# Bilinear products of all embedding field pairs, feeding a three-layer MLP

A Trainium2 kernel in raw Bass, and a series of changes to it. Each change is traced through the code, then its result is given.

The Pool engine gathers embedding rows of fields 4 to 31 into `emb`, while fields 0 to 3 are fetched by one-hot matmuls on PE from table blocks parked in `tbl`, the tail columns of `emb`. Couples of two gathered fields are transposed on PE; all couples are split by the scalar and vector engines into a high and a low part, and spread by the sync queue's DMAs into `q`; the pair kernels come in 16 chunks through `raw`, are split the same way with `khi`, and are spread into `r` or `rdiag`. In 128 steps `contract` fills a two-bank PSUM tile, `multiply` on the vector engine multiplies it by `et`, and `sum_pairs` reduces the products with `sel` into the `ACC` bank, from which `take_pairs` copies them to `pij`. The tail runs the MLP on `pij` with the folded weights `wc`. Every cross-engine order is a hand-written semaphore count, and slots of `raw`, `khi`, `r`, `q` and `prod` are reused once the matching count is reached.

## The inputs

The reference program's inputs, by name, type and shape:

~~~text
dense_ctx: float32 [512, 16]
ids: int32 [512, 32]
tbl_0: float32 [1000, 64]
tbl_1: float32 [1000, 64]
tbl_2: float32 [1000, 64]
tbl_3: float32 [1250, 64]
tbl_4: float32 [12500, 64]
tbl_5: float32 [1000, 64]
tbl_6: float32 [1250, 64]
tbl_7: float32 [125000, 64]
tbl_8: float32 [12500, 64]
tbl_9: float32 [1250, 64]
tbl_10: float32 [1250, 64]
tbl_11: float32 [1250, 64]
tbl_12: float32 [1250, 64]
tbl_13: float32 [12500, 64]
tbl_14: float32 [1000, 64]
tbl_15: float32 [125000, 64]
tbl_16: float32 [125000, 64]
tbl_17: float32 [1250, 64]
tbl_18: float32 [1000, 64]
tbl_19: float32 [1250, 64]
tbl_20: float32 [12500, 64]
tbl_21: float32 [12500, 64]
tbl_22: float32 [12500, 64]
tbl_23: float32 [1250, 64]
tbl_24: float32 [1250, 64]
tbl_25: float32 [1000, 64]
tbl_26: float32 [12500, 64]
tbl_27: float32 [1250, 64]
tbl_28: float32 [1250, 64]
tbl_29: float32 [1000, 64]
tbl_30: float32 [1250, 64]
tbl_31: float32 [1250, 64]
W_top1: float32 [272, 512]
b_top1: float32 [512]
W_top2: float32 [512, 256]
b_top2: float32 [256]
W_top3: float32 [256, 1]
L0_rec_kernel: float32 [64, 496, 64]
L0_rec_W: float32 [256, 496]
L0_rec_b: float32 [256]
~~~

## The kernel

This version passes the check below.

~~~python
from contextlib import ExitStack
import numpy as np
import concourse.bass as bass
from concourse import mybir
F32 = mybir.dt.float32
F32R = mybir.dt.float32r
I32 = mybir.dt.int32
U32 = mybir.dt.uint32
ALU = mybir.AluOpType
ACT = mybir.ActivationFunctionType
P = 128
BATCH = 512
BT = BATCH // P
FIELDS = 32
D = 64
COUPLES = FIELDS // 2
PAIRS = FIELDS * (FIELDS - 1) // 2
D1 = 256
DENSE = 16
H1 = 512
H2 = 256
GROUPS = COUPLES * (COUPLES - 1) // 2
GROUP_COLS = 4 * D
CHUNK_GROUPS = 8
CHUNK_COLS = CHUNK_GROUPS * GROUP_COLS
HALF_COLS = CHUNK_COLS // 2
GROUP_CHUNKS = GROUPS // CHUNK_GROUPS
DIAG = GROUP_CHUNKS
ORDER = (0, 2, 3, 4, 1) + tuple(range(5, COUPLES))
LOOKUP_PLACES = (0, 4)
LOOKED_UP = len(LOOKUP_PLACES)
LOOKUP_ROWS = (1000, 1000, 1000, 1250)
LOOKUP_PARTS = 125
LOOKUP_MAX = max(LOOKUP_ROWS) // LOOKUP_PARTS
T_SLOTS = 3
PROD_SLOTS = 4
Q_SLOTS = 3
S_SLOTS = 2
R_SLOTS = 3
ONEHOT_SLOTS = 8
RAW_SLOTS = 3
HI_SLOTS = 2
STRIP = 32
FILL_TILES = 64
FILLS = 4
def make_plan():
    steps, first = [], {}
    for n in range(COUPLES):
        first[n] = len(steps)
        block = [("group", m, n) for m in range(n)]
        if n % 2:
            block.insert(1 if n == 1 else 0, ("diag", n - 1, n))
        steps += block
    group_step = [k for k, s in enumerate(steps) if s[0] == "group"]
    last_use = {}
    for k, (kind, m, n) in enumerate(steps):
        last_use[n] = k
        if kind == "diag":
            last_use[m] = k
    couples_at = {k: [] for k in range(len(steps))}
    late_couples_at = {k: [] for k in range(len(steps))}
    for n in range(COUPLES):
        at = 0 if n < 3 else 2 if n < 5 else first[n] - (6 if n < 8 else 8 if n == 8 else 10)
        couples_at[at].append(n)
        late_couples_at[at + (1 if n > 7 else 0)].append(n)
    order = [0, DIAG] + list(range(1, GROUP_CHUNKS))
    chunks_at = {k: [] for k in range(len(steps))}
    late_chunks_at = {k: [] for k in range(len(steps))}
    for c in order:
        at = 0 if c in (0, DIAG) else max(group_step[c * CHUNK_GROUPS] - (11 if c < R_SLOTS else 14), 1)
        chunks_at[at].append(c)
        late_chunks_at[at + 3 if at else 0].append(c)
    return steps, group_step, last_use, couples_at, late_couples_at, chunks_at, late_chunks_at, order
(STEPS, GROUP_STEP, LAST_USE, COUPLES_AT, LATE_COUPLES_AT, CHUNKS_AT, LATE_CHUNKS_AT,
 CHUNK_ORDER) = make_plan()
N_STEPS = len(STEPS)
BATCHES = N_STEPS // 2
FILL_BATCHES = FILL_TILES // 4
LAG = 3
def lookup_rows():
    part = np.arange(LOOKUP_PARTS)[:, None]
    return np.concatenate([part * (v // LOOKUP_PARTS) + np.arange(v // LOOKUP_PARTS)
                           for v in LOOKUP_ROWS], axis=1).astype(np.float32)
def fields_of(place):
    return 2 * ORDER[place], 2 * ORDER[place] + 1
def pair_index(i, j):
    i, j = min(i, j), max(i, j)
    return i * FIELDS - i * (i + 1) // 2 + j - i - 1
def chunk_pairs():
    return [(i, j) for kind, m, n in STEPS if kind == "group" for j in fields_of(n) for i in fields_of(m)]
def diag_pairs():
    return [pair_index(*fields_of(m)) for m in range(COUPLES)]
def slot_pairs():
    rows = [PAIRS] * (FILLS * P)
    for k, (kind, m, n) in enumerate(STEPS):
        for jj in range(2):
            tile = 2 * k + jj
            row = tile // FILL_TILES * P + STRIP * (tile % 4) + 2 * (tile % FILL_TILES // 4)
            if kind == "group":
                for half in range(2):
                    rows[row + half] = pair_index(fields_of(m)[half], fields_of(n)[jj])
            else:
                rows[row] = pair_index(*fields_of((m, n)[jj]))
    return rows
def build(nc, ids, ids_t, row_numbers, tables, k_chunks, w_slots, b_pair, w1, b1, w2, b2, w3, dense_t, out):
    with ExitStack() as ctx:
        def sb(name, shape, dt=F32):
            return ctx.enter_context(nc.sbuf_tensor(name, shape, dt))
        def sem(name):
            return ctx.enter_context(nc.semaphore(name))
        ids_sb = sb("ids_sb", [P, FIELDS, BT], I32)
        emb = sb("emb", [P, BT, FIELDS * D])
        et = sb("et", [P, COUPLES, BATCH])
        split = sb("split", [P, S_SLOTS, 2, BATCH], F32R)
        q = sb("q", [P, Q_SLOTS, 2, 2, BATCH], F32R)
        raw = sb("raw", [P, RAW_SLOTS, HALF_COLS])
        khi = sb("khi", [P, HI_SLOTS, HALF_COLS], F32R)
        r = sb("r", [P, R_SLOTS, CHUNK_COLS], F32R)
        rdiag = sb("rdiag", [P, CHUNK_COLS], F32R)
        row_of = sb("row_of", [LOOKUP_PARTS, sum(LOOKUP_ROWS) // LOOKUP_PARTS])
        prod = sb("prod", [P, PROD_SLOTS, 2, BATCH])
        pij = sb("pij", [P, FILLS, BATCH])
        ident = sb("ident", [P, P])
        sel = sb("sel", [P, 2 * STRIP - 2])
        w_sb = sb("w_sb", [P, 2, FILLS * P])
        bp_sb = sb("bp_sb", [P, 2])
        w1_sb = sb("w1_sb", [P, 2, H1])
        w1d_sb = sb("w1d_sb", [DENSE, H1])
        b1_sb = sb("b1_sb", [P, H1 // P])
        w2_sb = sb("w2_sb", [P, H1 // P, H2])
        b2_sb = sb("b2_sb", [P, H2 // P])
        w3_sb = sb("w3_sb", [P, H2 // P])
        dense_sb = sb("dense_sb", [DENSE, BATCH])
        wc = sb("wc", [P, FILLS, H1])
        bc = sb("bc", [P, H1 // P])
        y_sb = sb("y_sb", [1, BATCH])
        tbl = emb[0:LOOKUP_PARTS, :, (FIELDS - LOOKUP_MAX) * D:]
        onehot = et[0:LOOKUP_PARTS, COUPLES - ONEHOT_SLOTS:, :]
        ids_all = pij[0:LOOKUP_PARTS, :, :].bitcast(I32)
        h1 = emb[:, 0, :].rearrange("p (m b) -> p m b", b=BATCH)
        h2 = emb[:, 1, 0:2 * BATCH].rearrange("p (m b) -> p m b", b=BATCH)
        ps = ctx.enter_context(nc.psum_tensor("ps", [P, 8, BATCH], F32))
        def t_tile(k):
            s = k % T_SLOTS
            return ps[:, 2 * s:2 * s + 2, :]
        ACC, TP = 6, 7
        COUPLE_BANK = [ACC if n in LOOKUP_PLACES else TP for n in range(COUPLES)]
        H1_BANK = (4, 5, 0, 1)
        H2_BANK = (2, 3)
        ids_loaded = sem("ids_loaded")
        weights_loaded = sem("weights_loaded")
        mlp_loaded = sem("mlp_loaded")
        gathered = [sem(f"gathered{c}") for c in range(COUPLES)]
        raw_loaded = [sem(f"raw_loaded{s}") for s in range(RAW_SLOTS)]
        r_spread = [sem(f"r_spread{s}") for s in range(R_SLOTS)]
        diag_spread = sem("diag_spread")
        q_spread = [sem(f"q_spread{s}") for s in range(Q_SLOTS)]
        lookup_loaded = [sem(f"lookup_loaded{m}") for m in range(LOOKED_UP)]
        onehot_ready = sem("onehot_ready")
        onehot_used = sem("onehot_used")
        consts_zeroed = sem("consts_zeroed")
        ident_ready = sem("ident_ready")
        sel_ready = sem("sel_ready")
        wc_summed = sem("wc_summed")
        wc_ready = sem("wc_ready")
        bc_summed = sem("bc_summed")
        bc_ready = sem("bc_ready")
        transposed = sem("transposed")
        et_ready = sem("et_ready")
        q_hi_ready = sem("q_hi_ready")
        q_lo_ready = sem("q_lo_ready")
        k_hi_ready = sem("k_hi_ready")
        k_lo_ready = sem("k_lo_ready")
        t_ready = sem("t_ready")
        prod_ready = sem("prod_ready")
        pairs_summed = sem("pairs_summed")
        pij_ready = sem("pij_ready")
        h1_summed = sem("h1_summed")
        h1_ready = [sem(f"h1_ready{m}") for m in range(H1 // P)]
        h2_summed = sem("h2_summed")
        h2_ready = [sem(f"h2_ready{m}") for m in range(H2 // P)]
        y_summed = sem("y_summed")
        y_ready = sem("y_ready")
        stored = sem("stored")
        place = {c: s for s, c in enumerate(CHUNK_ORDER)}
        def wait_chunk_spread(eng, c):
            if c == DIAG:
                eng.wait_ge(diag_spread, 64)
            else:
                eng.wait_ge(r_spread[c % R_SLOTS], 64 * (c // R_SLOTS + 1))
        def wait_q_spread(eng, n):
            eng.wait_ge(q_spread[n % Q_SLOTS], 64 * (n // Q_SLOTS + 1))
        def lookup_blocks(m):
            blocks = [v // LOOKUP_PARTS for v in LOOKUP_ROWS]
            return [(f, c, sum(blocks[:f]) + c) for c in range(LOOKUP_MAX) for f in (2 * m, 2 * m + 1)
                    if c < blocks[f]]
        lookup_order = [x for m in range(LOOKED_UP) for x in lookup_blocks(m)]
        block = ctx.enter_context(nc.Block())
        @block.sync
        def _(sp):
            def load_chunk(s):
                if s >= RAW_SLOTS:
                    wait_chunk_spread(sp, CHUNK_ORDER[s - RAW_SLOTS])
                sp.dma_start(raw[:, s % RAW_SLOTS, :], k_chunks[CHUNK_ORDER[s]]).then_inc(
                    raw_loaded[s % RAW_SLOTS], 16)
            def load_lookup(m):
                sp.dma_start(ids_all[:, 2 * m:2 * m + 2, :],
                             ids_t[2 * m:2 * m + 2, :].unsqueeze(0).broadcast_to([LOOKUP_PARTS, 2, BATCH])
                             ).then_inc(lookup_loaded[m], 16)
                if m == 0:
                    sp.dma_start(row_of[:, :], row_numbers).then_inc(lookup_loaded[m], 16)
                for f in (2 * m, 2 * m + 1):
                    sp.dma_start(tbl[:, f, 0:LOOKUP_ROWS[f] // LOOKUP_PARTS * D],
                                 tables[f].rearrange("(p c) d -> p (c d)", p=LOOKUP_PARTS)
                                 ).then_inc(lookup_loaded[m], 16)
            def spread_chunk(c):
                s = place[c]
                sp.wait_ge(k_lo_ready, s + 1)
                if c != DIAG and c >= R_SLOTS:
                    sp.wait_ge(t_ready, GROUP_STEP[(c - R_SLOTS + 1) * CHUNK_GROUPS - 1] + 1)
                dst = rdiag[:, :] if c == DIAG else r[:, c % R_SLOTS, :]
                done = diag_spread if c == DIAG else r_spread[c % R_SLOTS]
                for row, src in ((0, khi[:, s % HI_SLOTS, :].bitcast(F32)), (D, raw[:, s % RAW_SLOTS, :])):
                    for half in range(2):
                        sp.dma_start(dst[row:row + D, half * HALF_COLS:(half + 1) * HALF_COLS].bitcast(F32),
                                     src[half * D:(half + 1) * D, :]).then_inc(done, 16)
            def spread_couple(n):
                sp.wait_ge(q_lo_ready, n + 1)
                if n >= Q_SLOTS:
                    sp.wait_ge(t_ready, LAST_USE[n - Q_SLOTS] + 1)
                for field in range(2):
                    for half in range(2):
                        sp.dma_start(
                            q[half * D:(half + 1) * D, n % Q_SLOTS, field, :, :].bitcast(F32),
                            split[field * D:(field + 1) * D, n % S_SLOTS, :, :].bitcast(F32),
                        ).then_inc(q_spread[n % Q_SLOTS], 16)
            sp.dma_start(ids_sb[:, :, :], ids).then_inc(ids_loaded, 16)
            load_lookup(0)
            load_chunk(0)
            sp.dma_start(w1_sb[:, :, :], w1[0:D1, :].rearrange("(o p) m -> p o m", p=P)).then_inc(weights_loaded, 16)
            sp.dma_start(bp_sb[:, :], b_pair).then_inc(weights_loaded, 16)
            sp.dma_start(b1_sb[:, :], b1).then_inc(weights_loaded, 16)
            sp.dma_start(w_sb[:, :, :], w_slots).then_inc(weights_loaded, 16)
            spread_chunk(CHUNK_ORDER[0])
            sp.wait_ge(gathered[ORDER[1]], 16 * 2 * BT)
            load_chunk(1)
            load_lookup(1)
            spread_couple(0)
            spread_couple(1)
            load_chunk(2)
            spread_chunk(DIAG)
            sp.dma_start(w1d_sb[:, :], w1[D1:D1 + DENSE, :]).then_inc(mlp_loaded, 16)
            sp.dma_start(dense_sb[:, :], dense_t).then_inc(mlp_loaded, 16)
            sp.dma_start(b2_sb[:, :], b2).then_inc(mlp_loaded, 16)
            sp.dma_start(w3_sb[:, :], w3).then_inc(mlp_loaded, 16)
            for k in range(N_STEPS):
                for n in LATE_COUPLES_AT[k]:
                    if n >= 2:
                        spread_couple(n)
                for c in LATE_CHUNKS_AT[k]:
                    if k:
                        spread_chunk(c)
                    s = place[c] - 1 + RAW_SLOTS
                    if RAW_SLOTS <= s < len(CHUNK_ORDER):
                        load_chunk(s)
                if k == N_STEPS // 2:
                    sp.dma_start(w2_sb[:, :, :], w2.rearrange("(k p) m -> p k m", p=P)).then_inc(mlp_loaded, 16)
            sp.wait_ge(y_ready, 1)
            sp.dma_start(out.rearrange("b o -> o b"), y_sb[:, :]).then_inc(stored, 16)
            sp.wait_ge(stored, 16)
        @block.gpsimd
        def _(pool):
            nc.gpsimd.memset(ident[:, :], 0.0).then_inc(consts_zeroed, 1)
            pool.wait_ge(consts_zeroed, 1)
            nc.gpsimd.affine_select(out=ident[:, :], in_=ident[:, :], compare_op=ALU.not_equal, fill=1.0,
                                    base=0, pattern=[[-1, P]], channel_multiplier=1).then_inc(ident_ready, 1)
            pool.wait_ge(ids_loaded, 16)
            for f in range(2 * LOOKED_UP, FIELDS):
                if f == FIELDS - LOOKUP_MAX:
                    pool.wait_ge(onehot_used, len(lookup_order))
                for bt in range(BT):
                    pool.indirect_dma_start(
                        emb[:, bt, f * D:(f + 1) * D], None, tables[f],
                        bass.IndirectOffsetOnAxis(ids_sb[:, f, bt:bt + 1].bitcast(U32), 0),
                    ).then_inc(gathered[f // 2], 16)
        @block.scalar
        def _(act):
            def chunk_hi(c):
                s = place[c]
                act.wait_ge(raw_loaded[s % RAW_SLOTS], 16 * (s // RAW_SLOTS + 1))
                if s >= HI_SLOTS:
                    wait_chunk_spread(act, CHUNK_ORDER[s - HI_SLOTS])
                nc.scalar.activation(khi[:, s % HI_SLOTS, :], raw[:, s % RAW_SLOTS, :],
                                     ACT.Copy).then_inc(k_hi_ready, 1)
            def couple_hi(n):
                looked_up = sum(x <= n for x in LOOKUP_PLACES)
                if n in LOOKUP_PLACES:
                    act.wait_ge(onehot_used, sum(len(lookup_blocks(m)) for m in range(looked_up)))
                else:
                    act.wait_ge(transposed, n + 1 - looked_up)
                nc.scalar.activation(et[:, n, :], ps[:, COUPLE_BANK[n], :], ACT.Copy).then_inc(et_ready, 1)
                if n >= S_SLOTS:
                    wait_q_spread(act, n - S_SLOTS)
                nc.scalar.activation(split[:, n % S_SLOTS, 0, :], ps[:, COUPLE_BANK[n], :],
                                     ACT.Copy).then_inc(q_hi_ready, 1)
            def take_pairs(f):
                act.wait_ge(pairs_summed, FILL_BATCHES * (f + 1))
                nc.scalar.activation(pij[:, f, :], ps[:, ACC, :], ACT.Copy).then_inc(pij_ready, 1)
            chunk_hi(CHUNK_ORDER[0])
            for k in range(N_STEPS):
                for n in COUPLES_AT[k]:
                    couple_hi(n)
                    if n == 1:
                        chunk_hi(DIAG)
                        for f in range(FILLS):
                            act.wait_ge(wc_summed, f + 1)
                            nc.scalar.activation(wc[:, f, :], ps[:, f, :], ACT.Copy).then_inc(wc_ready, 1)
                for c in CHUNKS_AT[k]:
                    if k:
                        chunk_hi(c)
                b = (k - LAG) // 2
                if k % 2 and k > LAG and (b + 1) % FILL_BATCHES == 0:
                    take_pairs(b // FILL_BATCHES)
            take_pairs(FILLS - 1)
            act.wait_ge(bc_ready, 1)
            for m in range(0, H1 // P, 2):
                act.wait_ge(h1_summed, m + 1)
                nc.scalar.activation(h1[:, m, :], ps[:, H1_BANK[m], :], ACT.Relu,
                                     bias=bc[:, m:m + 1]).then_inc(h1_ready[m], 1)
            act.wait_ge(mlp_loaded, 80)
            act.wait_ge(h2_summed, 1)
            nc.scalar.activation(h2[:, 0, :], ps[:, H2_BANK[0], :], ACT.Relu,
                                 bias=b2_sb[:, 0:1]).then_inc(h2_ready[0], 1)
            act.wait_ge(y_summed, 1)
            nc.scalar.activation(y_sb[:, :], ps[0:1, TP, :], ACT.Copy).then_inc(y_ready, 1)
        @block.vector
        def _(dve):
            def chunk_lo(c):
                s = place[c]
                dve.wait_ge(k_hi_ready, s + 1)
                nc.vector.tensor_tensor(raw[:, s % RAW_SLOTS, :], raw[:, s % RAW_SLOTS, :],
                                        khi[:, s % HI_SLOTS, :].bitcast(F32),
                                        ALU.subtract).then_inc(k_lo_ready, 1)
            def couple_lo(n):
                dve.wait_ge(q_hi_ready, n + 1)
                nc.vector.tensor_tensor(split[:, n % S_SLOTS, 1, :], et[:, n, :],
                                        split[:, n % S_SLOTS, 0, :].bitcast(F32),
                                        ALU.subtract).then_inc(q_lo_ready, 1)
            def multiply(k):
                kind, m, n = STEPS[k]
                dve.wait_ge(t_ready, k + 1)
                if k >= PROD_SLOTS:
                    dve.wait_ge(pairs_summed, (k - PROD_SLOTS) // 2 + 1)
                p_i = et[:, m, :].unsqueeze(1).broadcast_to([P, 2, BATCH]) if kind == "group" else et[:, m:n + 1, :]
                nc.vector.tensor_tensor(prod[:, k % PROD_SLOTS, :, :], t_tile(k), p_i,
                                        ALU.mult).then_inc(prod_ready, 1)
            def make_onehots(start, end):
                for i in range(start, end):
                    f, c, row = lookup_order[i]
                    if i >= ONEHOT_SLOTS:
                        dve.wait_ge(onehot_used, i - ONEHOT_SLOTS + 1)
                    dve.wait_ge(lookup_loaded[f // 2], 64 if f < 2 else 48)
                    nc.vector.tensor_scalar(onehot[:, i % ONEHOT_SLOTS, :], ids_all[:, f, :],
                                            row_of[:, row:row + 1], None, ALU.is_equal).then_inc(onehot_ready, 1)
            nc.vector.memset(sel[:, :], 0.0).then_inc(sel_ready, 1)
            dve.wait_ge(sel_ready, 1)
            nc.vector.memset(sel[0:D, STRIP - 2:STRIP - 1], 1.0).then_inc(sel_ready, 1)
            nc.vector.memset(sel[D:P, STRIP - 1:STRIP], 1.0).then_inc(sel_ready, 1)
            first_lookups = len(lookup_blocks(0))
            make_onehots(0, first_lookups)
            chunk_lo(CHUNK_ORDER[0])
            couple_lo(0)
            couple_lo(1)
            chunk_lo(DIAG)
            make_onehots(first_lookups, first_lookups + ONEHOT_SLOTS)
            dve.wait_ge(bc_summed, 1)
            dve.wait_ge(weights_loaded, 64)
            nc.vector.tensor_tensor(bc[:, :], ps[:, 4, 0:H1 // P], b1_sb[:, :], ALU.add).then_inc(bc_ready, 1)
            for k in range(N_STEPS):
                if LOOKUP_PLACES[1] in COUPLES_AT[k]:
                    make_onehots(first_lookups + ONEHOT_SLOTS, len(lookup_order))
                for n in LATE_COUPLES_AT[k]:
                    if n >= 2:
                        couple_lo(n)
                for c in LATE_CHUNKS_AT[k]:
                    if k:
                        chunk_lo(c)
                multiply(k)
            for m in range(1, H1 // P, 2):
                dve.wait_ge(h1_summed, m + 1)
                dve.wait_ge(bc_ready, 1)
                nc.vector.tensor_scalar(h1[:, m, :], ps[:, H1_BANK[m], :], bc[:, m:m + 1], 0.0,
                                        ALU.add, ALU.max).then_inc(h1_ready[m], 1)
            dve.wait_ge(mlp_loaded, 80)
            dve.wait_ge(h2_summed, 2)
            nc.vector.tensor_scalar(h2[:, 1, :], ps[:, H2_BANK[1], :], b2_sb[:, 1:2], 0.0,
                                    ALU.add, ALU.max).then_inc(h2_ready[1], 1)
        @block.tensor
        def _(pe):
            def look_up(start, end):
                for i in range(start, end):
                    f, c, row = lookup_order[i]
                    m = f // 2
                    if m == 1:
                        pe.wait_ge(q_hi_ready, LOOKUP_PLACES[0] + 1)
                    pe.wait_ge(lookup_loaded[m], 64 if m == 0 else 48)
                    pe.wait_ge(onehot_ready, i + 1)
                    half = f % 2 * D
                    nc.tensor.matmul(ps[half:half + D, ACC, :], tbl[:, f, c * D:(c + 1) * D],
                                     onehot[:, i % ONEHOT_SLOTS, :], start=(c == 0),
                                     stop=(c == LOOKUP_ROWS[f] // LOOKUP_PARTS - 1)).then_inc(onehot_used, 1)
            def transpose_couple(n):
                c = ORDER[n]
                pe.wait_ge(gathered[c], 16 * 2 * BT)
                before = [x for x in range(n) if x not in LOOKUP_PLACES]
                if before:
                    pe.wait_ge(q_hi_ready, before[-1] + 1)
                for bt in range(BT):
                    last = nc.tensor.transpose(ps[:, TP, bt * P:(bt + 1) * P],
                                               emb[:, bt, 2 * c * D:2 * (c + 1) * D], ident[:, :])
                last.then_inc(transposed, 1)
            def contract(k):
                kind, m, n = STEPS[k]
                if kind == "group":
                    g = GROUP_STEP.index(k)
                    c = g // CHUNK_GROUPS
                    at = g % CHUNK_GROUPS * GROUP_COLS
                    weights = [r[:, c % R_SLOTS, at + jj * P:at + (jj + 1) * P] for jj in range(2)]
                    right = [q[:, n % Q_SLOTS, jj] for jj in range(2)]
                else:
                    c = DIAG
                    weights = [rdiag[:, x * P:(x + 1) * P] for x in (m, n)]
                    right = [q[:, x % Q_SLOTS, 1] for x in (m, n)]
                    wait_q_spread(pe, m)
                wait_chunk_spread(pe, c)
                wait_q_spread(pe, n)
                if k >= T_SLOTS:
                    pe.wait_ge(prod_ready, k - T_SLOTS + 1)
                for jj in range(2):
                    for part in range(2):
                        last = nc.tensor.matmul(t_tile(k)[:, jj, :], weights[jj], right[jj][:, part, :],
                                                start=(part == 0), stop=(part == 1))
                last.then_inc(t_ready, 1)
            def sum_pairs(b):
                pe.wait_ge(prod_ready, 2 * b + 2)
                at = b % FILL_BATCHES
                if b == 0:
                    pe.wait_ge(q_hi_ready, LOOKUP_PLACES[1] + 1)
                if b >= FILL_BATCHES and at == 0:
                    pe.wait_ge(pij_ready, b // FILL_BATCHES)
                for x in range(4):
                    k = 2 * b + x // 2
                    last = nc.tensor.matmul(ps[STRIP * x:STRIP * (x + 1), ACC, :],
                                            sel[:, STRIP - 2 - 2 * at:2 * STRIP - 2 - 2 * at],
                                            prod[:, k % PROD_SLOTS, x % 2, :],
                                            start=(at == 0), stop=(at == FILL_BATCHES - 1))
                last.then_inc(pairs_summed, 1)
            def fold_weights(f):
                for o in range(2):
                    last = nc.tensor.matmul(ps[:, f, :], w_sb[:, o, f * P:(f + 1) * P], w1_sb[:, o, :],
                                            start=(o == 0), stop=(o == 1))
                last.then_inc(wc_summed, 1)
            first_lookups = len(lookup_blocks(0))
            look_up(0, first_lookups)
            pe.wait_ge(ident_ready, 1)
            transpose_couple(1)
            pe.wait_ge(weights_loaded, 64)
            for m in range(H1 // P):
                for o in range(2):
                    last = nc.tensor.matmul(ps[:, 4, m:m + 1], w1_sb[:, o, m * P:(m + 1) * P], bp_sb[:, o:o + 1],
                                            start=(o == 0), stop=(o == 1))
            last.then_inc(bc_summed, 1)
            for f in range(FILLS):
                fold_weights(f)
            pe.wait_ge(sel_ready, 3)
            for k in range(N_STEPS):
                for n in COUPLES_AT[k]:
                    if n == LOOKUP_PLACES[1]:
                        look_up(first_lookups + ONEHOT_SLOTS, len(lookup_order))
                    elif n >= 2:
                        if n + 1 == LOOKUP_PLACES[1]:
                            look_up(first_lookups, first_lookups + ONEHOT_SLOTS)
                        transpose_couple(n)
                if k < 2:
                    pe.wait_ge(wc_ready, 2 * k + 2)
                if k == 2:
                    pe.wait_ge(bc_ready, 1)
                contract(k)
                if k % 2 and k >= LAG:
                    sum_pairs((k - LAG) // 2)
            def h1_early(m):
                nc.tensor.matmul(ps[:, H1_BANK[m], :], w1d_sb[:, m * P:(m + 1) * P], dense_sb[:, :],
                                 start=True, stop=False)
                for f in range(FILLS - 1):
                    nc.tensor.matmul(ps[:, H1_BANK[m], :], wc[:, f, m * P:(m + 1) * P], pij[:, f, :],
                                     start=False, stop=False)
            pe.wait_ge(mlp_loaded, 80)
            pe.wait_ge(pij_ready, FILLS - 1)
            pe.wait_ge(prod_ready, N_STEPS - 2)
            for m in (0, 1):
                h1_early(m)
            sum_pairs(BATCHES - 1)
            for m in (2, 3):
                h1_early(m)
            pe.wait_ge(pij_ready, FILLS)
            for m in range(H1 // P):
                nc.tensor.matmul(ps[:, H1_BANK[m], :], wc[:, FILLS - 1, m * P:(m + 1) * P], pij[:, FILLS - 1, :],
                                 start=False, stop=True).then_inc(h1_summed, 1)
            for kk in range(H1 // P):
                pe.wait_ge(h1_ready[kk], 1)
                for m in range(H2 // P):
                    mm = nc.tensor.matmul(ps[:, H2_BANK[m], :], w2_sb[:, kk, m * P:(m + 1) * P], h1[:, kk, :],
                                          start=(kk == 0), stop=(kk == H1 // P - 1))
                    if kk == H1 // P - 1:
                        mm.then_inc(h2_summed, 1)
            for kk in range(H2 // P):
                pe.wait_ge(h2_ready[kk], 1)
                mm = nc.tensor.matmul(ps[0:1, TP, :], w3_sb[:, kk:kk + 1], h2[:, kk, :],
                                      start=(kk == 0), stop=(kk == H2 // P - 1))
            mm.then_inc(y_summed, 1)
def kernel(**inputs):
    import numpy as _np
    import concourse.bacc as _bacc
    from concourse import mybir as _mybir
    from concourse.bass_utils import run_bass_kernel_spmd as _run
    a = {name: _np.asarray(x) for name, x in inputs.items()}
    k = a["L0_rec_kernel"]
    pairs = chunk_pairs()
    blocks = [k[:, pair_index(i, j), :] if i < j else k[:, pair_index(i, j), :].T for i, j in pairs]
    group_part = _np.stack(blocks, axis=1).reshape(D, GROUP_CHUNKS, 2, HALF_COLS)
    diag_part = _np.concatenate([k[:, _np.array(diag_pairs()), :], _np.zeros((D, COUPLES, D), k.dtype)], axis=2)
    k_chunks = _np.concatenate([group_part, diag_part.reshape(D, 1, 2, HALF_COLS)], axis=1)
    k_chunks = k_chunks.transpose(1, 2, 0, 3).reshape(GROUP_CHUNKS + 1, P, HALF_COLS)
    w = _np.concatenate([a["L0_rec_W"], _np.zeros((D1, 1), k.dtype)], axis=1)[:, _np.array(slot_pairs())]
    arrays = {
        "ids_t": a["ids"].T[:2 * LOOKED_UP],
        "row_numbers": lookup_rows(),
        "ids": a["ids"].reshape(BT, P, FIELDS).transpose(1, 2, 0),
        "k_chunks": k_chunks,
        "w_slots": w.reshape(2, P, FILLS * P).transpose(1, 0, 2),
        "b_pair": a["L0_rec_b"].reshape(2, P).T,
        "w1": a["W_top1"],
        "b1": a["b_top1"].reshape(H1 // P, P).T,
        "w2": a["W_top2"],
        "b2": a["b_top2"].reshape(H2 // P, P).T,
        "w3": a["W_top3"].reshape(H2 // P, P).T,
        "dense_t": a["dense_ctx"].T,
    }
    for f in range(FIELDS):
        arrays[f"tbl_{f}"] = a[f"tbl_{f}"]
    arrays = {f"in_{name}": _np.ascontiguousarray(x) for name, x in arrays.items()}
    nc = _bacc.Bacc("TRN2", target_bir_lowering=False, num_devices=1)
    dram = {name[3:]: nc.dram_tensor(name, x.shape, _mybir.dt.from_np(x.dtype), kind="ExternalInput").ap()
            for name, x in arrays.items()}
    out = nc.dram_tensor("out_0", (BATCH, 1), _mybir.dt.float32, kind="ExternalOutput").ap()
    tables = [dram.pop(f"tbl_{f}") for f in range(FIELDS)]
    build(nc, tables=tables, out=out, **dram)
    result = _run(nc, [arrays], core_ids=[0])
    return result.results[0]["out_0"]
~~~

## The check

Each version is built for the chip and then run in the instruction-level simulator with its race detector on. The run must end, and the outputs must be finite and agree with the reference within bounds. A version can fail by a data race (a PSUM bank conflict among them), a semaphore race, a deadlock, NaN or inf, wrong values, a read of memory that it has not written, or a refusal by the build. The simulator fills memory that was never written with NaN and refuses most reads of bytes that still belong to an earlier tile.

## Change 1, to the kernel above

~~~diff
--- before.py
+++ after.py
@@ -243,9 +243,9 @@
             sp.dma_start(w_sb[:, :, :], w_slots).then_inc(weights_loaded, 16)
             spread_chunk(CHUNK_ORDER[0])
             sp.wait_ge(gathered[ORDER[1]], 16 * 2 * BT)
-            load_chunk(1)
             load_lookup(1)
             spread_couple(0)
+            load_chunk(1)
             spread_couple(1)
             load_chunk(2)
             spread_chunk(DIAG)
@@ -306,12 +306,12 @@
             def take_pairs(f):
                 act.wait_ge(pairs_summed, FILL_BATCHES * (f + 1))
                 nc.scalar.activation(pij[:, f, :], ps[:, ACC, :], ACT.Copy).then_inc(pij_ready, 1)
-            chunk_hi(CHUNK_ORDER[0])
+            for c in CHUNKS_AT[0]:
+                chunk_hi(c)
             for k in range(N_STEPS):
                 for n in COUPLES_AT[k]:
                     couple_hi(n)
                     if n == 1:
-                        chunk_hi(DIAG)
                         for f in range(FILLS):
                             act.wait_ge(wc_summed, f + 1)
                             nc.scalar.activation(wc[:, f, :], ps[:, f, :], ACT.Copy).then_inc(wc_ready, 1)
~~~

The change issues `load_chunk(1)` after `load_lookup(1)` and `spread_couple(0)`, and moves `chunk_hi(DIAG)` on the scalar engine from behind `couple_hi(1)` to a loop over `CHUNKS_AT[0]` ahead of the steps. Two things are to be checked: whether `k_hi_ready` still counts chunks in the order `chunk_lo` assumes, and whether `load_chunk(1)` can issue without anything the scalar engine runs after `chunk_hi(DIAG)`.

`CHUNKS_AT[0]` holds 0 and then `DIAG`; every other chunk gets a step of at least 1. The scalar engine therefore raises `k_hi_ready` to 1 with chunk 0 and to 2 with `DIAG`, whose `place` is 1. `chunk_lo` waits for `s + 1`, which is 1 and 2, so the counts match.

`chunk_hi(DIAG)` waits for `raw_loaded[1]` at 16, and the first increment of that semaphore comes from `load_chunk(1)`. On the sync queue that call now stands behind `spread_couple(0)`, which starts with `sp.wait_ge(q_lo_ready, n + 1)`, a wait for 1. That count comes from `couple_lo(0)`, which first waits for `q_hi_ready` at 1. `q_hi_ready` first rises in `couple_hi(0)`, which the scalar engine is given after `chunk_hi(DIAG)`; the Trainium skill's page "PSUM — Partial Sum Buffer" states that ScalarE's queue is strict FIFO.

The circle is closed: `raw_loaded[1]` stands at 0 of 16, `q_lo_ready` at 0 of 1 and `q_hi_ready` at 0 of 1, each held by the next. The kernel deadlocks.

Verdict: it deadlocks.

Result: the version deadlocked.

~~~text
DeadlockException: Deadlock detected!
simulate(): machine quiescent with 27 timeline(s) still parked — deadlock:
  core 0 I-1400: parked on DeviceAcquire { device: Engine { engine: PE, component: WAIT_STAGE }, role: OTHER, parts: DeviceParts { mask: 65535, mode: 0 } }
  core 0 I-1400: parked on SemWait { wait: SyncWait { sync_type: semaphore, id: 142, ant_name: Some("q_hi_ready"), wait_mode: sem_ge_imm, wait_value: Some(2), wait_reg: None }, receive_overhead_ns: 29 }
  core 0 I-1401: parked on DeviceAcquire { device: Engine { engine: PE, component: WAIT_STAGE }, role: OTHER, parts: DeviceParts { mask: 65535, mode: 0 } }
  core 0 I-1402: parked on DeviceAcquire { device: Engine { engine: PE, component: WAIT_STAGE }, role: OTHER, parts: DeviceParts { mask: 65535, mode: 0 } }
[cut]
~~~

## Change 2, to the kernel above

~~~diff
--- before.py
+++ after.py
@@ -243,9 +243,9 @@
             sp.dma_start(w_sb[:, :, :], w_slots).then_inc(weights_loaded, 16)
             spread_chunk(CHUNK_ORDER[0])
             sp.wait_ge(gathered[ORDER[1]], 16 * 2 * BT)
-            load_chunk(1)
             load_lookup(1)
             spread_couple(0)
+            load_chunk(1)
             spread_couple(1)
             load_chunk(2)
             spread_chunk(DIAG)
@@ -306,7 +306,8 @@
             def take_pairs(f):
                 act.wait_ge(pairs_summed, FILL_BATCHES * (f + 1))
                 nc.scalar.activation(pij[:, f, :], ps[:, ACC, :], ACT.Copy).then_inc(pij_ready, 1)
-            chunk_hi(CHUNK_ORDER[0])
+            for c in CHUNKS_AT[0]:
+                chunk_hi(c)
             for k in range(N_STEPS):
                 for n in COUPLES_AT[k]:
                     couple_hi(n)
~~~

The change issues `load_chunk(1)` after `load_lookup(1)` and `spread_couple(0)`, and runs `chunk_hi` over `CHUNKS_AT[0]` before the steps while keeping the call `chunk_hi(DIAG)` after `couple_hi(1)`. Two things are to be checked: whether the `raw_loaded` wait in the first `chunk_hi(DIAG)` can be met before `couple_hi(0)` runs, and whether each `k_hi_ready` count matches the chunk `chunk_lo` takes it for.

The loop over `CHUNKS_AT[0]` calls `chunk_hi(0)` and then `chunk_hi(DIAG)`, both ahead of `couple_hi(0)` in the scalar engine's program. `place[DIAG]` is 1, so the second call waits for `raw_loaded[1]` at 16, which `load_chunk(1)` supplies. The sync queue reaches that load only past `spread_couple(0)`, whose `sp.wait_ge(q_lo_ready, n + 1)` needs 1. The vector engine gives it in `couple_lo(0)` after `dve.wait_ge(q_hi_ready, n + 1)`, again 1, and the first `q_hi_ready` increment belongs to `couple_hi(0)`. Scalar waits for sync, sync for vector, vector for scalar, with all three counts at 0: a deadlock.

`k_hi_ready` would also be miscounted. The kept call makes `DIAG` count twice, as 2 and 3, while `chunk_lo(1)`, with `place` 2, takes 3 as its own chunk. The repeat also reads `raw` slot 1 with nothing ordering it against the in-place subtract of `chunk_lo(DIAG)`. This second fault is never met, because the repeated call sits behind the blocked one on the same in-order engine.

Verdict: it deadlocks.

Result: the version deadlocked.

~~~text
DeadlockException: Deadlock detected!
simulate(): machine quiescent with 28 timeline(s) still parked — deadlock:
  core 0 I-1402: parked on DeviceAcquire { device: Engine { engine: PE, component: WAIT_STAGE }, role: OTHER, parts: DeviceParts { mask: 65535, mode: 0 } }
  core 0 I-1402: parked on SemWait { wait: SyncWait { sync_type: semaphore, id: 142, ant_name: Some("q_hi_ready"), wait_mode: sem_ge_imm, wait_value: Some(2), wait_reg: None }, receive_overhead_ns: 29 }
  core 0 I-1403: parked on DeviceAcquire { device: Engine { engine: PE, component: WAIT_STAGE }, role: OTHER, parts: DeviceParts { mask: 65535, mode: 0 } }
  core 0 I-1404: parked on DeviceAcquire { device: Engine { engine: PE, component: WAIT_STAGE }, role: OTHER, parts: DeviceParts { mask: 65535, mode: 0 } }
[cut]
~~~

## Change 3, to the kernel above

~~~diff
--- before.py
+++ after.py
@@ -306,12 +306,12 @@
             def take_pairs(f):
                 act.wait_ge(pairs_summed, FILL_BATCHES * (f + 1))
                 nc.scalar.activation(pij[:, f, :], ps[:, ACC, :], ACT.Copy).then_inc(pij_ready, 1)
-            chunk_hi(CHUNK_ORDER[0])
+            for c in CHUNKS_AT[0]:
+                chunk_hi(c)
             for k in range(N_STEPS):
                 for n in COUPLES_AT[k]:
                     couple_hi(n)
                     if n == 1:
-                        chunk_hi(DIAG)
                         for f in range(FILLS):
                             act.wait_ge(wc_summed, f + 1)
                             nc.scalar.activation(wc[:, f, :], ps[:, f, :], ACT.Copy).then_inc(wc_ready, 1)
~~~

The change moves `chunk_hi(DIAG)` on the scalar engine from behind `couple_hi(1)` to a loop over `CHUNKS_AT[0]` ahead of the steps, leaving the sync queue as it was. Two things are to be checked: whether `load_chunk(1)` can issue without anything the scalar engine runs after `chunk_hi(DIAG)`, and whether `k_hi_ready` and the `khi` slots still follow `CHUNK_ORDER`.

Ahead of `load_chunk(1)` the sync queue waits for `k_lo_ready` at 1, in `spread_chunk(CHUNK_ORDER[0])`, and for `gathered[ORDER[1]]` at 128. The first comes from `chunk_lo(0)`, which needs `chunk_hi(0)` and, earlier on the vector engine, 16 one-hots. Those need `lookup_loaded[0]` at 64, from four DMAs, and `onehot_used` from `look_up(0, first_lookups)`, which with `m` 0 skips its `q_hi_ready` wait. The 128 comes from eight gathers of fields 4 and 5, ahead of Pool's `onehot_used` wait at field 22. Of the scalar engine's work only `chunk_hi(0)` is needed, so `raw_loaded[1]` reaches 16.

`CHUNKS_AT[0]` is 0 then `DIAG`, and the `if k:` guard skips that list inside the loop, so each is counted once: `k_hi_ready` is 1, then 2, matching places 0 and 1. They take fresh `khi` slots 0 and 1. Places 2 and 3 reuse these after `wait_chunk_spread` sees 64 on `r_spread[0]` and on `diag_spread`. `chunk_lo(DIAG)` rewrites `raw` slot 1 after count 2, when the scalar read is complete.

Verdict: it passes the check.

Result: the version passed the check.

## Change 4, to the kernel above

~~~diff
--- before.py
+++ after.py
@@ -243,9 +243,9 @@
             sp.dma_start(w_sb[:, :, :], w_slots).then_inc(weights_loaded, 16)
             spread_chunk(CHUNK_ORDER[0])
             sp.wait_ge(gathered[ORDER[1]], 16 * 2 * BT)
-            load_chunk(1)
             load_lookup(1)
             spread_couple(0)
+            load_chunk(1)
             spread_couple(1)
             load_chunk(2)
             spread_chunk(DIAG)
@@ -311,7 +311,6 @@
                 for n in COUPLES_AT[k]:
                     couple_hi(n)
                     if n == 1:
-                        chunk_hi(DIAG)
                         for f in range(FILLS):
                             act.wait_ge(wc_summed, f + 1)
                             nc.scalar.activation(wc[:, f, :], ps[:, f, :], ACT.Copy).then_inc(wc_ready, 1)
~~~

The change issues `load_chunk(1)` after `load_lookup(1)` and `spread_couple(0)`, and removes the call `chunk_hi(DIAG)` that followed `couple_hi(1)`. Two things are to be checked: whether the load into the `raw` slot of `DIAG` is ordered before `chunk_lo(DIAG)` uses that slot, and whether the `khi` slot of `DIAG` is written before `chunk_lo(DIAG)` and `spread_chunk(DIAG)` read it.

`load_chunk(1)` fills `raw` slot 1 and raises `raw_loaded[1]` to 16; the one wait for that value was in the deleted call. `chunk_lo(DIAG)` waits for `k_hi_ready` alone, at 2. Nothing now waits for that load's own count before the in-place subtract. A later load on the same queue can be a substitute where it runs on all the DMA engines that the earlier one used: the Trainium skill's page "DMA: Bandwidth & Descriptors" says that each engine's semaphore increment lands only after every earlier write from that engine. The slot is protected through `load_chunk(2)`, a load of the same shape issued behind `load_chunk(1)`, whose full count is waited for ahead of the `k_hi_ready` count of 2.

`khi` has two slots, and `DIAG`, at place 1, owns slot 1. The `if k:` guard skips `CHUNKS_AT[0]`, so the scalar engine's second `chunk_hi` is chunk 1 at step 1. Its place is 2: it waits for `raw_loaded[2]` and `r_spread[0]`, both of which are met, writes slot 0 and raises `k_hi_ready` to 2. That releases `chunk_lo(DIAG)`, which reads slot 1. Slot 1's first writer is chunk 2, at place 3, which waits for `diag_spread`, itself behind this subtract. The fault lies in this one instruction: the unwritten `khi` operand fails it however the load lands: uninitialized memory is read.

Verdict: it reads memory that it has not written, or goes out of bounds.

Result: the version read memory that it had not written, or went out of bounds.

~~~text
RuntimeError: Attempt to read data for sbuf tensor khi (id: 12) accessed memory that's uninitialized
~~~
